# A change to a kernel

A Trainium2 kernel in raw Bass. Each change is traced through the code before it is run; then its result is given, and at the end why.

## The inputs

From the reference program:

~~~python
kernel_name = 'mk_hybrid_d1_jaxref_r8_1a0f43'
~~~

The reference program's inputs, by name, type and shape:

~~~text
L0_attn_a_x: float32 [2, 1024, 256]
L0_attn_a_Wq: float32 [256, 256]
L0_attn_a_Wk: float32 [256, 256]
L0_attn_a_Wv: float32 [256, 256]
L0_attn_a_Wo: float32 [256, 256]
L0_attn_b_attn_norm_w: float32 [256]
L0_attn_b_Wq: float32 [256, 256]
L0_attn_b_Wk: float32 [256, 256]
L0_attn_b_Wv: float32 [256, 256]
L0_attn_b_conv_q: float32 [256, 4]
L0_attn_b_conv_k: float32 [256, 4]
L0_attn_b_conv_v: float32 [256, 4]
L0_attn_b_Wbeta: float32 [32, 256]
L0_attn_b_out_norm_w: float32 [256]
L0_attn_b_Wout: float32 [256, 256]
L0_attn_b_mlp_norm_w: float32 [256]
L0_attn_b_Wgate: float32 [704, 256]
L0_attn_b_Wup: float32 [704, 256]
L0_attn_b_Wdown: float32 [256, 704]
L0_ffn_w_up_q: int32 [1024, 256]
L0_ffn_w_up_scale: float32 [1024, 4]
L0_ffn_b_up: float32 [1024]
L0_ffn_w_up_lora_a: float32 [256, 16]
L0_ffn_w_up_lora_b: float32 [16, 1024]
L0_ffn_w_down_q: int32 [256, 1024]
L0_ffn_w_down_scale: float32 [256, 16]
L0_ffn_b_down: float32 [256]
L0_ffn_w_down_lora_a: float32 [1024, 16]
L0_ffn_w_down_lora_b: float32 [16, 256]
~~~

## The kernel

This version passes the check below. Parts that the changes do not touch are left out, as marked.

~~~python
import concourse.bass as bass
from concourse import mybir
from contextlib import ExitStack
F32 = mybir.dt.float32
BF16 = mybir.dt.bfloat16
I32 = mybir.dt.int32
ACT = mybir.ActivationFunctionType
ALU = mybir.AluOpType
AX = mybir.AxisListType
B, T, D = 2, 1024, 256
H, DK = 32, 8
W = 128
NB = T // W
BT = B * W
KT = D // 128
HH = D // 128
HPH = H // HH
FF = 1024
FT = FF // 128
RANK = 16
QBLK = 64
INTER = 704
IT = (INTER + 127) // 128
TAPS = 4
C = 4
NC_ = W // C
VH = 2
VR = DK // VH
PAIRS_K = [(i, j) for j in range(C - 1) for i in range(j + 1, C)]
KV = DK + VR
PAIRS_Q = [(i, j) for i in range(C) for j in range(i + 1)]
NPK, NPQ = len(PAIRS_K), len(PAIRS_Q)
PIECE_PAIRS = [(0, 0), (0, 1), (1, 0), (1, 1), (0, 2), (2, 0)]
SROWS = DK * len(PIECE_PAIRS)
MROW = SROWS
PADROW = SROWS + 3
BIG = 1e30
LOG_EXP_SET = "natural_log_exp_and_others"
LN_EPS, RMS_EPS, L2_MIN2 = 1e-5, 1e-6, 1e-24
HALF = FT // 2
SUB = 32
SPAN = W + SUB
VE = DK + 1
RING = 3
STEP = 3
AHEAD = 3
PASS1 = [(0, s) for s in range(13, 21)] + [(1, s) for s in range(24, 32)]
DONE_EARLY = 3
HOLD_AT = 10
NEXT_AT = {"rstd": 3, "turn": 6, "queries": 8, "keys": 9, "second": 11, "third": 13}
TURN_AT = 22
UPG = HPH // 2
NG = B * HH
def layer_program(nc, a):
    with ExitStack() as ctx:
        def sb(name, shape, dt=F32):
            return ctx.enter_context(nc.sbuf_tensor(name, shape, dt))
        def sem(name):
            return ctx.enter_context(nc.semaphore(name))
        q_pieces = nc.dram_tensor("q_pieces", (NB, 3, HH, 128, B, W), BF16, kind="Internal").ap()
        k_pieces = nc.dram_tensor("k_pieces", (3, HH, 128, B, W + T), BF16, kind="Internal").ap()
        lane_q = nc.dram_tensor("lane_q", (B, HH, 128, W), F32, kind="Internal").ap()
        lane_k = nc.dram_tensor("lane_k", (B, HH, 128, W), F32, kind="Internal").ap()
        lane_v = nc.dram_tensor("lane_v", (B, HH, 128, W), F32, kind="Internal").ap()
        lane_o = nc.dram_tensor("lane_o", (B, HH, 128, W), F32, kind="Internal").ap()
        ident = sb("ident", [128, 128])
        ones = sb("ones", [128, 128])
        head_sum = sb("head_sum", [128, 128])
        to_lanes = sb("to_lanes", [128, B * HH, 128])
        identb = sb("identb", [128, 128], BF16)
        nidentb = sb("nidentb", [128, 128], BF16)
        edge_mask = sb("edge_mask", [128, 2 * SUB], BF16)
        tri_mask = sb("tri_mask", [128, 2 * W], BF16)
# ... lines 74 to 80 left out
        wgu = sb("wgu", [128, KT, 2 * INTER])
        wdown_b = sb("wdown_b", [128, IT, D])
        norm_w = sb("norm_w", [128, 3, KT])
        conv_w = sb("conv_w", [128, 3, HH, TAPS])
# ... lines 85 to 109 left out
        hid = sb("hid", [128, FT, BT])
        hid_c = sb("hid_c", [128, HALF, BT])
        sqk = sb("sqk", [128, 2, HH * BT])
        conv = sb("conv", [128, 3, HH * BT])
# ... lines 114 to 149 left out
        bank = [ctx.enter_context(nc.psum_tensor(f"bank{i}", [128, 512], F32)) for i in range(8)]
# ... lines 151 to 261 left out
        N_UNITS = B * H // 2
        STACK_DMAS = 2 * len(PIECE_PAIRS) + 1
# ... lines 264 to 302 left out
        def slot(n, g):
            return (n * NG + g) % RING
        def turns(n, g):
            return (n * NG + g) // RING + 1
        @block.sync
        def _(sp):
            def load_x(n):
                if n >= 2:
                    sp.wait_ge(tm_ready, n - 1)
                sp.dma_start(x_next, x_v[n:n + 1].rearrange("n p b d -> (n p) b d")).then_inc(x_loaded, 16)
            def load_residual(n):
                sp.wait_ge(x_used, n + 1)
                sp.dma_start(x_in[:], x_v[n:n + 1].rearrange("n p b d -> (n p) b d")).then_inc(x_again, 16)
# ... lines 316 to 325 left out
            def load_pad(n, r):
                sp.dma_start(k_stack[PADROW:PADROW + 1, r],
                             a["pad_row"][:, n * W:(n + 2) * W].rearrange("a (o t) -> a o t", o=1)
                             .broadcast_to([1, HPH, 2 * W])).then_inc(pad_in[r], 16)
            def next_stacks(n, g):
                sp.wait_ge(scores2, (n * NG + g - RING + 1) * UPG)
                load_stacks(n, g)
                if n == 1 and g < RING:
                    load_pad(1, slot(n, g))
# ... lines 335 to 344 left out
            def load_max(n, g):
                sp.wait_ge(m_copied, n * NG + g + 1)
                for j in range(3):
                    sp.dma_start(q_stack[MROW + j:MROW + j + 1, slot(n, g)], m_rows[j * HPH:(j + 1) * HPH, g % 2, :]
                                 ).then_inc(m_in[slot(n, g)], 16)
            def outputs_out(n):
                sp.wait_ge(o_ready, n + 1)
                sp.dma_start(lane_o.rearrange("b hh (h v) t -> (b hh h) (v t)", v=VR),
                             o_l.rearrange("p v c i -> p (v c i)")).then_inc(o_out, 16)
            def outputs_in(n):
                sp.wait_ge(o_out, n * 16 + 16)
                for hh in range(HH):
                    sp.dma_start(o_t[:, hh], lane_o[:, hh].rearrange("b p t -> p b t")).then_inc(o_in, 16)
# ... lines 358 to 374 left out
            def body(t, scan=True, following=True, front=True):
                n = t + 1
                if following:
                    next_stacks(n, 3)
                if front:
                    pieces_to_dram(t + 2)
                    sp.wait_ge(pieces_out, (t + 2) * 144 + 144)
                    next_stacks(t + 2, 0)
                if following:
                    load_max(n, 3)
                if front:
                    next_stacks(t + 2, 1)
                    next_stacks(t + 2, 2)
                    load_max(t + 2, 0)
                    load_max(t + 2, 1)
                if scan:
                    outputs_out(t)
                    outputs_in(t)
                if front:
                    load_max(t + 2, 2)
                    load_residual(t + 2)
                if following:
                    to_lanes_dma(n, scan)
                if t + 3 < NB:
                    load_x(t + 3)
                if scan:
                    sp.wait_ge(out_ready, t + 1)
                    sp.dma_start(out_v[t:t + 1].rearrange("n p b d -> (n p) b d"), z_c[:]
                                 ).then_inc(out_stored, 16)
# ... lines 404 to 427 left out
            for g in range(DONE_EARLY):
                load_max(0, g)
            body(-1, scan=False)
            for t in range(NB - 2):
                body(t)
            body(NB - 2, front=False)
            body(NB - 1, following=False, front=False)
            sp.wait_ge(out_stored, 16 * NB + 16)
        @block.gpsimd
        def _(pool):
# ... lines 438 to 447 left out
            def done(ins):
                nonlocal steps
                steps += 1
                ins.then_inc(gstep, 1)
                pool.wait_ge(gstep, steps)
            def first_terms(n):
                pool.wait_ge(scanned, n + 1)
                terms_of(pool, slice(0, NC_ // 2)).then_inc(terms_ready, 1)
            def ffn_bias(n):
                pool.wait_ge(x1_ready, n + 1)
                pool.wait_ge(tok_ready, n * 3 + 2)
                for b in range(B):
                    last = pool.tensor_tensor(x1[:, b], x1[:, b], b_dn[:], ALU.add)
                last.then_inc(x1b_ready, 1)
            def residual(n):
                pool.wait_ge(y_ready, n + 1)
                pool.tensor_tensor(x2_c[:], x2_c[:], z_c[:], ALU.add).then_inc(xy_ready, 1)
            def ffn_bias_c(n):
                pool.wait_ge(tok_c_ready, n * 2 + 2)
                for b in range(B):
                    last = pool.tensor_tensor(z_c[:, b], z_c[:, b], b_dn[:], ALU.add)
                last.then_inc(x3b_ready, 1)
            def pair_rows(n):
                pool.wait_ge(pairs_copied, n + 1)
                at = NPK
                for i in range(C):
                    last = pool.tensor_copy(mm_[:, i, 0:i + 1, :], pair_l[:, at:at + i + 1, :])
                    at += i + 1
                last.then_inc(pairs_kept, 1)
            def values_til(n):
                pool.wait_ge(tm_ready, n + 1)
                pool.tensor_copy(first[:, :, :, :, DK], til[:, :, :, DK:KV].rearrange("p c i v -> p c v i")
                                 ).then_inc(til_ready, 1)
            def body(t, scan=True, following=True):
                nonlocal steps
                steps = 0
                if scan:
                    first_terms(t)
                if following:
                    ffn_bias(t + 1)
                if scan:
                    residual(t)
                    ffn_bias_c(t)
                if following:
                    pair_rows(t + 1)
                    values_til(t + 1)
                pool.sem_clear(gstep)
            body(-1, scan=False)
            for t in range(NB - 2):
                body(t)
            body(NB - 2)
            body(NB - 1, following=False)
        @block.scalar
        def _(act):
            nc.scalar.preload_act_table_set(LOG_EXP_SET)
            act.dma_start(wqkv_a[:], a["wqkv_a"].rearrange("(k p) n -> p k n", p=128)).then_inc(early_in, 16)
            act.dma_start(q_up.rearrange("p (k n) -> p k n", k=KT),
                          a["q_up"].rearrange("(k p) n -> p k n", p=128)).then_inc(quant_in, 16)
            act.dma_start(q_dn.rearrange("p (k n) -> p k n", k=FT),
                          a["q_dn"].rearrange("(k p) n -> p k n", p=128)).then_inc(quant_in, 16)
            for half in range(128 // QBLK):
                rows = slice(half * QBLK, (half + 1) * QBLK)
                for scales, name, tiles in ((s_up, "s_up", KT), (s_dn, "s_dn", FT)):
                    src = a[name].rearrange("(k h) n -> h k n", h=128 // QBLK)[half:half + 1]
                    act.dma_start(scales[rows].rearrange("p (k n) -> p k n", k=tiles),
                                  src.broadcast_to([QBLK, tiles, src.shape[2]])).then_inc(quant_in, 16)
            for dst, src in [(lora_a_up, a["lora_a_up"]), (lora_b_dn, a["lora_b_dn"]),
                             (lora_b_up, a["lora_b_up"]), (lora_a_dn, a["lora_a_dn"])]:
                act.dma_start(dst, src).then_inc(lora_in, 16)
            steps = 0
            def done(ins):
                nonlocal steps
                steps += 1
                ins.then_inc(astep, 1)
                act.wait_ge(astep, steps)
            def rsqrt(dst, src, tmp, e, scale):
                done(act.activation(tmp, src, ACT.Ln, bias=eps[:, e:e + 1], scale=scale))
                return act.activation(dst, tmp, ACT.Exp, scale=-0.5)
            def norm_next(n):
                act.wait_ge(vars_next, n + 1)
                rsqrt(rstd[:], mv[:, :, 1], lnv[:], 0, 1.0).then_inc(rstd_next, 1)
            def turn_next(n):
                act.wait_ge(turned_next, n + 1)
                act.copy(feat_c[:].rearrange("p k b t -> p (k b t)"), bank[7][:]).then_inc(feat_next, 1)
            def norm_a(n, k):
                act.wait_ge(vars_ready, n * 2 + k)
                rsqrt(rstd[:], mv[:, :, 1], lnv[:], 0, 1.0).then_inc(rstd_ready, 1)
            def turn_a(n, k):
                act.wait_ge(turned, n * 3 + k)
                act.copy(feat[:].rearrange("p k b t -> p (k b t)"), bank[0][:]).then_inc(feat_ready, 1)
            def turn_c(n, k):
                act.wait_ge(turned_c, n * 2 + k)
                act.copy(feat_c[:].rearrange("p k b t -> p (k b t)"), bank[7][:]).then_inc(feat_c_ready, 1)
            def hold(n):
                act.wait_ge(z_ready, n + 1)
                act.wait_ge(out_stored, n * 16 + 16)
                act.copy(z_c[:], z[:])
                act.copy(x2_c[:], x2[:]).then_inc(held, 1)
            def piece_first(n, s, after_p):
                act.wait_ge(qkv_done, n * 3 + s + 1)
                if after_p and s == 0:
                    act.wait_ge(lanes_out, (n - 1) * 96)
                    act.wait_ge(prod_ready, (n - 1) * HH)
                act.copy(pieces[:, s, 0], bank[6 + s][:]).then_inc(piece1, 1)
            def piece_second(n, s):
                act.wait_ge(rest1, n * 2 + s + 1)
                act.copy(pieces[:, s, 1], bank[6 + s][:]).then_inc(piece2, 1)
            def piece_third(n, s):
                act.wait_ge(rest2, n * 2 + s + 1)
                act.copy(pieces[:, s, 2], bank[6 + s][:]).then_inc(piece3, 1)
            def values_out(n):
                act.wait_ge(qkv_done, n * 3 + 3)
                for b in range(B):
                    last = act.copy(v_ext[:, b, 1, :, 0:DK],
                                    bank[6][:, b * D:(b + 1) * D].rearrange("p (h d) -> p h d", d=DK))
                last.then_inc(v_done, 1)
            def max_rows(n, g):
                act.wait_ge(m_turned, n * NG + g + 1)
                if n * NG + g >= 2:
                    act.wait_ge(m_in[slot(n, g - 2)], turns(n, g - 2) * 48)
                act.copy(m_rows[:, g % 2], max_bank[0:3 * HPH, 0:W]).then_inc(m_copied, 1)
            def exp_of(n, u):
                act.wait_ge(scores2, n * N_UNITS + u + 1)
                act.activation(probs[:, u % 2], score_bank[u % 2][:], ACT.Exp,
                               scale=float(DK) ** -0.5).then_inc(exp_done, 1)
            def out_rows(n, g):
                act.wait_ge(pv_done, n * NG + g + 1)
                if g:
                    act.wait_ge(o_turned, n * NG + g)
                act.copy(o_rows, bank[5][:]).then_inc(o_copied, 1)
            def attention(n, after_c, front):
                for u in range(N_UNITS):
                    exp_of(n, u)
                    if u == HOLD_AT and after_c:
                        hold(n - 1)
                    if front:
# ... lines 584 to 596 left out
                    if u == TURN_AT:
                        max_rows(n, 3)
                    if u and u % UPG == 0:
                        out_rows(n, u // UPG - 1)
                out_rows(n, NG - 1)
# ... lines 602 to 607 left out
            def ffn_start(n):
                norm_a(n, 1)
                turn_a(n, 2)
            def ffn(n, lo, hi):
                for i in range(lo, hi):
                    act.wait_ge(hid_done, n * FT + i + 1)
                    act.activation(hid[:, i, :], bank[1 + i % 2][:, 0:BT], ACT.Relu,
                                   bias=b_up[:, i:i + 1]).then_inc(hid_ready, 1)
# ... lines 616 to 625 left out
            def beta_exp_of(n):
                act.wait_ge(projb_done, n * 4 + 1)
                act.activation(beta_l[:], bank[4][:, 0:W], ACT.Exp, scale=-1.0).then_inc(beta_exp, 1)
            def raw_of(n, s):
                act.wait_ge(projb_done, n * 4 + s + 2)
                for hh in range(HH):
                    last = act.copy(raw[:, s, hh, :, TAPS - 1:],
                                    bank[1 + s][:, hh * BT:(hh + 1) * BT].rearrange("p (b t) -> p b t", b=B))
                last.then_inc(raw_ready, 1)
            def silu_twice(n, s):
                act.wait_ge(conv_ready, n * 3 + s + 1)
                done(act.activation(conv[:, s], conv[:, s], ACT.Silu))
                act.activation(conv[:, s], conv[:, s], ACT.Silu).then_inc(silu_ready, 1)
                if s < 2:
                    act.wait_ge(silu_ready, n * 3 + s + 1)
                    act.activation(sqk[:, s], conv[:, s], ACT.Square).then_inc(sq_ready, 1)
            def l2_norms(n):
                for s in range(2):
                    act.wait_ge(ss_done, n * 2 + s + 1)
                    done(act.activation(sqk[:, s], bank[1 + s][:], ACT.Relu, bias=eps[:, 2:3]))
                    done(act.activation(sqk[:, s], sqk[:, s], ACT.Ln, bias=eps[:, 3:4]))
                    act.activation(sqk[:, s], sqk[:, s], ACT.Exp, scale=-0.5).then_inc(rn_ready, 1)
            def pairs_out(n):
                act.wait_ge(pairs_done, n + 1)
                act.copy(pair_l.rearrange("p a c -> p (a c)"), bank[3][:]).then_inc(pairs_copied, 1)
            def output_squares(n):
                act.wait_ge(o_in, n * 32 + 32)
                act.activation(o_n, o_t, ACT.Square).then_inc(osq_ready, 1)
            def output_rstd(n):
                act.wait_ge(oss_done, n + 1)
                rsqrt(rs_o[:], bank[6][:, 0:BT], rs_o[:], 1, 1.0 / D).then_inc(ors_ready, 1)
            def y_norm(n):
                act.wait_ge(y_ready, n + 1)
                for b in range(B):
                    done(act.activation(sq[:], z_c[:, b], ACT.Square, accum_out=lnv_c[:, b:b + 1]))
                rsqrt(rstd_c[:], lnv_c[:], lnt_c[:], 1, 1.0 / D).then_inc(rstd_c_ready, 1)
                act.wait_ge(rstd_c_ready, n * 2 + 1)
                for b in range(B):
                    last = act.activation(tok_c[:, b], z_c[:, b], ACT.Copy, scale=rstd_c[:, b:b + 1])
                last.then_inc(tok_c_ready, 1)
            def gate_of(n, i):
                m = inner[i][1]
                act.wait_ge(gu_done, n * IT + i + 1)
                if i >= 2:
                    act.wait_ge(act_ready, n * IT + i - 1)
                act.activation(gate[0:m, i % 2], bank[6 + i % 2][0:m, 0:BT], ACT.Silu).then_inc(gate_ready, 1)
            def norm_c(n):
                act.wait_ge(var_c_ready, n + 1)
                rsqrt(rstd_c[:], mv_c[:, :, 1], lnv_c[:], 0, 1.0).then_inc(rstd_c_ready, 1)
            def ffn_c(n, lo, hi):
                for i in range(lo, hi):
                    act.wait_ge(hid_c_done, n * FT + i + 1)
                    if i == HALF:
                        act.wait_ge(ffn_c_half, n + 1)
                    act.activation(hid_c[:, i % HALF, :], bank[6 + i % 2][:, 0:BT], ACT.Relu,
                                   bias=b_up[:, i:i + 1]).then_inc(hid_c_ready, 1)
            def body(t, scan=True, following=True, front=True):
                nonlocal steps
                steps = 0
                n = t + 1
                if scan and not following:
                    hold(t)
                if following:
                    attention(n, scan, front)
                    ffn_start(n)
                    ffn(n, 0, FT)
                if following:
                    norms_z(n)
                    turn_a(n, 3)
                    beta_exp_of(n)
                    raw_of(n, 0)
                    raw_of(n, 1)
                if front:
                    max_rows(t + 2, 2)
                if following:
                    raw_of(n, 2)
                if scan:
                    output_squares(t)
                    output_rstd(t)
                    y_norm(t)
                if scan:
                    turn_c(t, 1)
                if following:
                    silu_twice(n, 0)
                if scan:
                    gate_of(t, 0)
                if following:
                    silu_twice(n, 1)
                if scan:
                    gate_of(t, 1)
                if following:
                    silu_twice(n, 2)
                if scan:
                    for i in range(2, IT):
                        gate_of(t, i)
                nc.scalar.preload_act_table_set(LOG_EXP_SET)
                if following:
                    l2_norms(n)
                if scan:
                    norm_c(t)
                if following:
                    pairs_out(n)
                if scan:
                    turn_c(t, 2)
                    ffn_c(t, 0, FT)
                act.sem_clear(astep)
            act.wait_ge(early_in, 16 * (len(early) + 1))
            norm_next(0)
            turn_next(0)
            for s in range(2):
                piece_first(0, s, False)
            for s in range(2):
                piece_second(0, s)
            for s in range(2):
                piece_third(0, s)
            act.wait_ge(zeroed, 6)
            values_out(0)
            act.wait_ge(weights_in, 16 * (len(plain) + IT))
            for g in range(DONE_EARLY):
                max_rows(0, g)
            act.sem_clear(astep)
            body(-1, scan=False)
            for t in range(NB - 2):
                body(t)
            body(NB - 2, front=False)
            body(NB - 1, following=False, front=False)
        MAX_AT = {4 * AHEAD + STEP * s + STEP - 1: (dn, (DONE_EARLY * UPG + at) % N_UNITS) for at, (dn, s) in enumerate(PASS1)}
        PIECES_AT = {4 * AHEAD + STEP * 21 + k: (0, 3, k) for k in range(4)}
        OUT_AT = {4 * AHEAD + STEP * s + 1: g for g, s in enumerate((11, 19, 27))}
        FRONT_AT = {4 * AHEAD + STEP * s: what for s, what in ((1, "vars"), (3, "apply"))}
        CUTS = (4 * AHEAD + STEP * N_UNITS) // 4, 28, 29, NC_
        @block.vector
        def _(dve):
            steps = 0
            def mark(ins):
                nonlocal steps
                steps += 1
                ins.then_inc(vstep, 1)
                return steps
            def done(ins):
                dve.wait_ge(vstep, mark(ins))
            def flat(x):
                return x[:].rearrange("p b d -> p (b d)")
            def variance(src, st, m_v, ready):
                for b in range(B):
                    last = dve.bn_stats(st[:, b], src[:, b])
                done(last)
                for b in range(B):
                    last = dve.bn_aggr(m_v[:, b], st[:, b])
                last.then_inc(ready, 1)
            def subtract_scale(src, dst, m_v, rs, rs_sem, rs_count):
                dve.wait_ge(rs_sem, rs_count)
                for b in range(B):
                    last = dve.tensor_scalar(dst[:, b], src[:, b], m_v[:, b, 0:1], rs[:, b:b + 1],
                                             ALU.subtract, ALU.mult)
                return last
            def normalise(src, dst, st, m_v, rs, ready, rs_sem, rs_count):
                variance(src, st, m_v, ready)
                return subtract_scale(src, dst, m_v, rs, rs_sem, rs_count)
            def norm_next_vars(n):
                dve.wait_ge(x_loaded, n * 16 + 16)
                variance(x_next, stats, mv, vars_next)
            def norm_next_apply(n):
                subtract_scale(x_next, tok_next, mv, rstd, rstd_next, n + 1).then_inc(tok_next_ready, 1)
            def max_unit(n, u):
                g, v = divmod(u, UPG)
                dve.wait_ge(scores1, n * N_UNITS + u + 1)
                dve.tensor_reduce(mx[:, g, 2 * v:2 * v + 2],
                                  bank[1 + u % 2][:, 0:2 * SPAN].rearrange("p (h k) -> p h k", h=2),
                                  AX.X, ALU.max).then_inc(max_done, 1)
# ... lines 796 to 808 left out
            def max_pieces(n, g):
                before = None
                for step in range(4):
                    before = max_piece(n, g, step, before)
# ... lines 813 to 821 left out
            def first_residual(n):
                dve.wait_ge(wo_done, n + 1)
                dve.wait_ge(x_again, n * 16 + 16)
                done(dve.tensor_tensor(flat(x1), bank[1][:], flat(x_in), ALU.add))
                dve.nop().then_inc(x1_ready, 1)
                variance(x1, stats, mv, vars_ready)
            def first_apply(n):
                subtract_scale(x1, tok, mv, rstd, rstd_ready, n * 2 + 1).then_inc(tok_ready, 1)
# ... lines 830 to 837 left out
            def z_of(n):
                subtract_scale(x2, z, mv, rstd, rstd_ready, n * 2 + 2).then_inc(z_ready, 1)
            def convolve(n, s, front):
                dve.wait_ge(raw_ready, n * 3 + s + 1)
                if front and s == 0:
                    dve.wait_ge(pieces_out, n * 144 + 288)
                for tap in range(TAPS):
# ... lines 845 to 856 left out
            def keep_taps():
                dve.tensor_copy(raw[:, :, :, :, 0:TAPS - 1].rearrange("p s h b t -> p (s h b) t"),
                                raw[:, :, :, :, W:W + TAPS - 1].rearrange("p s h b t -> p (s h b) t"))
            def beta_of(n):
                dve.wait_ge(beta_exp, n + 1)
                done(dve.tensor_scalar(beta_l[:], beta_l[:], 1.0, None, ALU.add))
                dve.reciprocal(beta_l[:], beta_l[:]).then_inc(beta_ready, 1)
            def units(n):
                for s in range(2):
                    dve.wait_ge(rn_ready, n * 2 + s + 1)
                    dve.tensor_tensor(conv[:, s], conv[:, s], sqk[:, s], ALU.mult).then_inc(unit_ready, 1)
            def products(n, hh):
                if hh == 0:
                    dve.wait_ge(unit_ready, n * 2 + 2)
                kk = conv[:, 1, hh * BT:(hh + 1) * BT].rearrange("p (b c i) -> p b i c", b=B, i=C)
                qq = conv[:, 0, hh * BT:(hh + 1) * BT].rearrange("p (b c i) -> p b i c", b=B, i=C)
                at = 0
                for j in range(C - 1):
                    m = C - 1 - j
                    last = dve.tensor_tensor(prodk[:, hh, :, at:at + m, :], kk[:, :, j + 1:C],
                                             kk[:, :, j:j + 1].broadcast_to([128, B, m, NC_]), ALU.mult)
                    at += m
                for i in range(C):
                    m = i + 1
                    last = dve.tensor_tensor(prodk[:, hh, :, at:at + m, :], kk[:, :, 0:m],
                                             qq[:, :, i:i + 1].broadcast_to([128, B, m, NC_]), ALU.mult)
                    at += m
                last.then_inc(prod_ready, 1)
            def til_first(n):
                dve.wait_ge(lanes_in, n * 48 + 48)
                dve.wait_ge(beta_ready, n + 1)
                for src, width, lo in ((k_l, DK, 0), (v_l, VR, DK)):
                    last = dve.scalar_tensor_tensor(
                        out=til[:, :, :, lo:lo + width].rearrange("p c i k -> p k (c i)"), in0=src[:], scalar=-1.0,
                        in1=beta_l[:].rearrange("p (o t) -> p o t", o=1).broadcast_to([128, width, W]),
                        op0=ALU.mult, op1=ALU.mult)
                mark(last)
            def pair_scale(n):
                dve.wait_ge(pairs_copied, n + 1)
                bc = beta_l[:].rearrange("p (c i) -> p i c", i=C)
                at = 0
                for j in range(C - 1):
                    m = C - 1 - j
                    last = dve.scalar_tensor_tensor(out=pair_l[:, at:at + m, :], in0=pair_l[:, at:at + m, :], scalar=-1.0,
                                                    in1=bc[:, j + 1:C], op0=ALU.mult, op1=ALU.mult)
                    at += m
                mark(last)
                done(dve.tensor_copy(state[:, 0, :, :, C], state[:, NC_, :, :, C]))
            def til_column(n, j):
                m = C - 1 - j
                at = PAIRS_K.index((j + 1, j))
                g = pair_l[:, at:at + m, :].rearrange("p i (c o) -> p c i o", o=1).broadcast_to([128, NC_, m, KV])
                done(dve.tensor_tensor(tmp_til[:, :, 0:m], g, til[:, :, j:j + 1].broadcast_to([128, NC_, m, KV]), ALU.mult))
                last = dve.tensor_tensor(til[:, :, j + 1:C], til[:, :, j + 1:C], tmp_til[:, :, 0:m], ALU.add)
                if j == C - 2:
                    mark(last)
                    dve.wait_ge(vstep, steps)
                    dve.nop().then_inc(tm_ready, 1)
                else:
                    done(last)
# ... lines 917 to 933 left out
            def scan(n, lo, hi, following, front):
                kc = k_l[:].rearrange("p k (c i) -> p c k i", i=C)
                if lo == 0:
                    dve.wait_ge(til_ready, n + 1)
                    dve.wait_ge(pairs_kept, n + 1)
                other = None
                for c in range(lo, hi):
                    at = mark(dve.tensor_tensor(
                        first[:, c, :, :, 0:DK],
                        state[:, c, :, :, C].rearrange("p v (o k) -> p v o k", o=1).broadcast_to([128, VR, C, DK]),
                        til[:, c:c + 1, :, 0:DK].broadcast_to([128, VR, C, DK]), ALU.mult))
                    if following:
                        other = between(n + 1, 4 * c, other, front)
                    dve.wait_ge(vstep, at)
                    at = mark(dve.tensor_reduce(u_l[:, c], first[:, c], AX.X, ALU.add))
                    if following:
                        other = between(n + 1, 4 * c + 1, other, front)
                    dve.wait_ge(vstep, at)
                    at = mark(dve.tensor_tensor(
                        state[:, c, :, :, 0:C],
                        u_l[:, c].rearrange("p v (o i) -> p v o i", o=1).broadcast_to([128, VR, DK, C]),
                        kc[:, c:c + 1].broadcast_to([128, VR, DK, C]), ALU.mult))
                    if following:
                        other = between(n + 1, 4 * c + 2, other, front)
                    dve.wait_ge(vstep, at)
                    at = mark(dve.tensor_reduce(state[:, c + 1, :, :, C], state[:, c], AX.X, ALU.add))
                    if following:
                        other = between(n + 1, 4 * c + 3, other, front)
                    dve.wait_ge(vstep, at)
                    if (c + 1) * (DK + 1) >= NC_ // 2 * (DK + C) > c * (DK + 1):
                        dve.nop().then_inc(scanned, 1)
                return other
            def reduce_terms(half):
                cs = slice(half * NC_ // 2, (half + 1) * NC_ // 2)
                return dve.tensor_reduce(o_l[:, :, cs], out_terms, AX.X, ALU.add)
            def first_outputs(n):
                dve.wait_ge(terms_ready, n + 1)
                dve.wait_ge(pairs_kept, n + 1)
                done(reduce_terms(0))
                return mark(terms_of(dve, slice(NC_ // 2, NC_)))
            def second_outputs(terms):
                dve.wait_ge(vstep, terms)
                reduce_terms(1).then_inc(o_ready, 1)
# ... lines 977 to 984 left out
            def y_of(n):
                dve.wait_ge(wout_done, n + 1)
                dve.wait_ge(held, n + 1)
                dve.tensor_tensor(flat(z_c), bank[6][:], flat(z_c), ALU.add).then_inc(y_ready, 1)
            def act_of(n, i):
                m = inner[i][1]
                dve.wait_ge(gate_ready, n * IT + i + 1)
                if i == HALF:
                    dve.wait_ge(mlp_half, n + 1)
                dve.tensor_tensor(hid_c[0:m, i % HALF], bank[6 + i % 2][0:m, BT:2 * BT], gate[0:m, i % 2],
                                  ALU.mult).then_inc(act_ready, 1)
            def third_residual(n):
                dve.wait_ge(mlp_done, n + 1)
                dve.wait_ge(xy_ready, n + 1)
                for b in range(B):
                    last = dve.tensor_tensor(z_c[:, b], bank[5][:, b * D:(b + 1) * D], x2_c[:, b], ALU.add)
                done(last)
                variance(z_c, stats_c, mv_c, var_c_ready)
            def third_apply(n):
                subtract_scale(z_c, tok_c, mv_c, rstd_c, rstd_c_ready, n * 2 + 2).then_inc(tok_c_ready, 1)
            def result(n):
                dve.wait_ge(ffn_c_done, n + 1)
                dve.wait_ge(x3b_ready, n + 1)
                for b in range(B):
                    last = dve.tensor_tensor(z_c[:, b], bank[5][:, b * D:(b + 1) * D], z_c[:, b], ALU.add)
                last.then_inc(out_ready, 1)
            def body(t, has_scan=True, following=True, front=True):
                nonlocal steps
                steps = 0
                n = t + 1
                if has_scan:
                    scan(t, AHEAD, CUTS[0], following, front)
                else:
                    other = None
                    for at in range(4 * AHEAD, 4 * CUTS[0]):
                        other = between(n, at, other, front)
                if front:
# ... lines 1022 to 1028 left out
                if front:
                    for u in range(UPG + 4, 2 * UPG):
                        max_unit(t + 2, u)
                    max_pieces(t + 2, 1)
                if has_scan:
                    scan(t, CUTS[0], CUTS[1], False, False)
                if following:
                    first_residual(n)
                if has_scan:
                    scan(t, CUTS[1], CUTS[2], False, False)
                if following:
                    first_apply(n)
                if has_scan:
                    scan(t, CUTS[2], CUTS[3], False, False)
                    terms = first_outputs(t)
                if following:
                    second_residual(n, has_scan)
                if front:
                    max_unit(t + 2, 2 * UPG)
                    max_unit(t + 2, 2 * UPG + 1)
                if following:
                    z_of(n)
                if front:
                    for u in range(2 * UPG + 2, 3 * UPG):
                        max_unit(t + 2, u)
                if has_scan:
                    second_outputs(terms)
                if front:
                    max_pieces(t + 2, 2)
                if following:
                    beta_of(n)
                if following:
                    convolve(n, 0, front)
                    convolve(n, 1, front)
                if has_scan:
                    output_norm(t)
                if following:
                    convolve(n, 2, front)
                    keep_taps()
                if has_scan:
                    y_of(t)
                    act_of(t, 0)
                    act_of(t, 1)
                    act_of(t, 2)
                if has_scan:
                    act_of(t, 3)
                if has_scan:
                    for i in range(HALF, IT):
                        act_of(t, i)
                if following:
                    units(n)
                if following:
                    products(n, 0)
                if has_scan:
                    third_residual(t)
                if following:
                    products(n, 1)
                if has_scan:
                    third_apply(t)
                if following:
                    til_first(n)
                    pair_scale(n)
                    for j in range(C - 1):
                        til_column(n, j)
                    scan(n, 0, AHEAD, False, False)
                if has_scan:
                    result(t)
                dve.sem_clear(vstep)
            dve.nop().then_inc(x_used, 1)
            dve.nop().then_inc(out_stored, 16)
            dve.wait_ge(early_in, 16 * (len(early) + 1))
            norm_next_vars(0)
            dve.tensor_scalar(nidentb[:], ident[:], -1.0, None, ALU.mult).then_inc(nident_ready, 1)
            norm_next_apply(0)
            dve.wait_ge(zeroed, 6)
            dve.wait_ge(consts_in, 16 * len(consts))
            dve.wait_ge(pad_out, 16 * 3 * HH)
            dve.tensor_scalar(q_stack[:], q_stack[:], stack_cols[:, 0:1], None, ALU.add).then_inc(stack_init, 1)
            done(dve.memset(k_stack[:], 0.0))
            dve.tensor_scalar(k_stack[:], k_stack[:], stack_cols[:, 1:2], None, ALU.add).then_inc(stack_init, 1)
            dve.wait_ge(consts_in, 16 * len(consts))
            dve.tensor_copy(identb[:], ident[:])
            dve.tensor_copy(edge_mask[:], edge_mask_f)
            dve.tensor_copy(tri_mask[:], tri_mask_f).then_inc(consts_cast, 1)
            dve.wait_ge(quant_in, 16 * (2 + 2 * (128 // QBLK)))
            dve.scalar_tensor_tensor(out=w_up[:].rearrange("p k n -> p (k n)"), in0=q_up, scalar=-7.5,
                                     in1=s_up, op0=ALU.add, op1=ALU.mult)
            dve.scalar_tensor_tensor(out=w_dn[:].rearrange("p k n -> p (k n)"), in0=q_dn, scalar=-7.5,
                                     in1=s_dn, op0=ALU.add, op1=ALU.mult).then_inc(dequantised, 1)
            dve.wait_ge(dequantised, 1)
            dve.wait_ge(lora_prod, 1)
            for k in range(KT):
# ... lines 1121 to 1123 left out
            for k in range(FT // 2):
                w = w_dn[:, 2 * k:2 * k + 2, :].rearrange("p a n -> p (a n)")
                dve.tensor_tensor(w, w, bank[4 + k][:], ALU.add).then_inc(lora_added, 1)
            dve.wait_ge(weights_in, 16 * (len(plain) + IT))
            for k in range(KT):
                for w, i in ((wqkv_b[:, k], 0), (wbeta[:, k], 0), (wout_b[:, k], 1), (wgu[:, k], 2)):
# ... lines 1130 to 1135 left out
            dve.sem_clear(vstep)
            body(-1, has_scan=False)
            for t in range(NB - 2):
                body(t)
            body(NB - 2, front=False)
            body(NB - 1, following=False, front=False)
        @block.tensor
        def _(pe):
            f = feat[:].rearrange("p k b t -> p k (b t)")
            fc = feat_c[:].rearrange("p k b t -> p k (b t)")
            def turn(src, dst_bank):
                for k in range(KT):
                    for b in range(B):
                        at = (k * B + b) * W
                        last = pe.transpose(dst_bank[:, at:at + W], src[:, b, k * 128:(k + 1) * 128], ident[:])
                return last
            def turn_a(n, k):
                pe.wait_ge(tok_ready, n * 3 + k)
                turn(tok, bank[0]).then_inc(turned, 1)
                pe.wait_ge(feat_ready, n * 3 + k)
            def turn_next(n):
                pe.wait_ge(tok_next_ready, n + 1)
                turn(tok_next, bank[7]).then_inc(turned_next, 1)
            def turn_c(n, k):
                pe.wait_ge(tok_c_ready, n * 2 + k)
                turn(tok_c, bank[7]).then_inc(turned_c, 1)
            def to_tokens(dst, src, w, tiles):
                for b in range(B):
                    for k, m in tiles:
                        last = pe.matmul(dst[:, b * D:(b + 1) * D], src[0:m, k, b * W:(b + 1) * W],
                                         w[0:m, k, :], start=(k == 0), stop=(k == tiles[-1][0]))
                return last
            def to_tokens_c(w, tiles, final):
                for b in range(B):
                    for k, m in tiles:
                        last = pe.matmul(bank[5][:, b * D:(b + 1) * D], hid_c[0:m, k % HALF, b * W:(b + 1) * W],
                                         w[0:m, k, :], start=(b == 0 and k == 0), stop=(k == final),
                                         skip_group_check=True)
                return last
            def queries_keys(n, s):
                if s == 0:
                    pe.wait_ge(feat_next, n + 1)
                for hh in range(HH):
                    for k in range(KT):
                        last = pe.matmul(bank[6 + s][:, hh * BT:(hh + 1) * BT],
                                         wqkv_a[:, k, s * D + hh * 128:s * D + (hh + 1) * 128],
                                         fc[:, k], start=(hh == 0 and k == 0), stop=(k == KT - 1),
                                         skip_group_check=True)
                last.then_inc(qkv_done, 1)
            def leave_out(n, s, j, piece, rest):
                pe.wait_ge(piece, n * 2 + s + 1)
                pe.matmul(bank[6 + s][:], nidentb[:], pieces[:, s, j], start=False, stop=True,
                          skip_group_check=True).then_inc(rest, 1)
            def values_in(n, b):
                for k in range(KT):
                    last = pe.matmul(bank[6][:, b * D:(b + 1) * D], feat_c[:, k, b, :],
                                     wqkv_a[:, k, 2 * D:3 * D], start=(k == 0), stop=(k == KT - 1))
                if b == B - 1:
                    last.then_inc(qkv_done, 1)
            def scores_max(n, u):
                g, v = divmod(u, UPG)
                r = slot(n, g)
                if v == 0:
                    pe.wait_ge(stacks_in[r], turns(n, g) * 16 * STACK_DMAS)
                    if n == 0 and g < RING:
                        pe.wait_ge(pad_in[r], 16)
                    elif n == 1 and g < RING:
                        pe.wait_ge(pad_in[r], 32)
                    if g == DONE_EARLY and n:
                        pe.wait_ge(rn_ready, n * 2)
                if n or u >= 2:
# ... lines 1207 to 1209 left out
                for e in range(2):
                    pe.matmul(edges[:, :, e * W:e * W + SUB], identb[:],
                              edge_mask[:, e * SUB:(e + 1) * SUB].rearrange("p (o s) -> p o s", o=1)
                              .broadcast_to([128, 2, SUB]), start=(e == 0), stop=False, skip_group_check=True)
                for hp in range(2):
                    for s in range(W // SUB):
# ... lines 1216 to 1329 left out
            def ffn_down(n):
                pe.wait_ge(hid_ready, n * FT + FT)
                to_tokens(bank[3], hid, w_dn, [(k, 128) for k in range(FT)]).then_inc(ffn_done, 1)
# ... lines 1333 to 1340 left out
            def delta_in(n, front):
                for s in range(3):
                    if s == 2 and front:
                        turn_max(n + 1, 2)
                    for hh in range(HH):
# ... lines 1346 to 1350 left out
            def square_sums(n):
                for s in range(2):
                    pe.wait_ge(raw_ready, n * 3 + s + 1)
                    pe.wait_ge(sq_ready, n * 2 + s + 1)
                    pe.matmul(bank[1 + s][:], head_sum[:], sqk[:, s], start=True, stop=True).then_inc(ss_done, 1)
            def pairs(n):
                pe.wait_ge(raw_ready, n * 3 + 3)
                for hh in range(HH):
                    pe.wait_ge(prod_ready, n * HH + hh + 1)
                    for b in range(B):
                        g = b * HH + hh
                        last = pe.matmul(bank[3][:], to_lanes[:, g], prodk[:, hh, b].rearrange("p a c -> p (a c)"),
                                         start=(hh == 0 and b == 0), stop=(hh == HH - 1 and b == B - 1))
                last.then_inc(pairs_done, 1)
            def output_sums(n, front):
                pe.wait_ge(osq_ready, n + 1)
                if front:
                    pe.wait_ge(v_done, n + 3)
                    pe.wait_ge(m_copied, (n + 2) * NG + DONE_EARLY)
                for hh in range(HH):
                    last = pe.matmul(bank[6][:, 0:BT], ones[:], o_n[:, hh].rearrange("p b t -> p (b t)"),
                                     start=(hh == 0), stop=(hh == HH - 1))
                last.then_inc(oss_done, 1)
            def output_product(n):
                pe.wait_ge(on_ready, n + 1)
                pe.wait_ge(ors_ready, n + 1)
                to_tokens(bank[6], o_n.rearrange("p k b t -> p k (b t)"), wout_b,
                          [(k, 128) for k in range(KT)]).then_inc(wout_done, 1)
            def gate_up(n, i):
                m = inner[i][1]
                if i == 0:
                    pe.wait_ge(feat_c_ready, n * 2 + 1)
                    pe.wait_ge(y_ready, n + 1)
                if i >= 2:
                    pe.wait_ge(act_ready, n * IT + i - 1)
                for g in range(2):
                    for k in range(KT):
                        last = pe.matmul(bank[6 + i % 2][0:m, g * BT:(g + 1) * BT],
                                         wgu[:, k, g * INTER + 128 * i:g * INTER + 128 * i + m],
                                         fc[:, k], start=(k == 0), stop=(k == KT - 1))
                last.then_inc(gu_done, 1)
            def mlp_down(n, half, following):
                if half == 0:
                    if following:
                        pe.wait_ge(beta_exp, n + 2)
                    pe.wait_ge(act_ready, n * IT + HALF)
                    to_tokens_c(wdown_b, inner[:HALF], IT - 1).then_inc(mlp_half, 1)
                else:
                    pe.wait_ge(act_ready, n * IT + IT)
                    to_tokens_c(wdown_b, inner[HALF:], IT - 1).then_inc(mlp_done, 1)
            def ffn_c_up(n, lo, hi):
                for i in range(lo, hi):
                    if i == 0:
                        pe.wait_ge(feat_c_ready, n * 2 + 2)
                    if i >= 2:
                        pe.wait_ge(hid_c_ready, n * FT + i - 1)
                    for k in range(KT):
                        last = pe.matmul(bank[6 + i % 2][:, 0:BT], w_up[:, k, i * 128:(i + 1) * 128],
                                         fc[:, k], start=(k == 0), stop=(k == KT - 1))
                    last.then_inc(hid_c_done, 1)
            def ffn_c_down(n, half):
                pe.wait_ge(hid_c_ready, n * FT + (half + 1) * HALF)
                to_tokens_c(w_dn, [(k, 128) for k in range(half * HALF, (half + 1) * HALF)], FT - 1
                            ).then_inc((ffn_c_half, ffn_c_done)[half], 1)
            def body(t, scan=True, following=True, front=True):
                n = t + 1
                if following:
                    attention(n, scan, front)
                    ffn_up(n, 0, HALF, front)
                    ffn_up(n, HALF, FT, front)
                    ffn_down(n)
                if front:
                    for v in range(2 * UPG, DONE_EARLY * UPG):
                        scores_max(t + 2, v)
                if following:
                    turn_a(n, 3)
                    beta_in(n, front)
                    delta_in(n, front)
                if scan:
                    output_sums(t, front)
                    output_product(t)
                if scan:
                    turn_c(t, 1)
                    for i in range(IT):
                        gate_up(t, i)
                if following:
                    square_sums(n)
                if scan:
                    mlp_down(t, 0, following)
                    mlp_down(t, 1, following)
                if following:
                    pairs(n)
                if scan:
                    turn_c(t, 2)
                    ffn_c_up(t, 0, HALF + 2)
                    ffn_c_down(t, 0)
                    ffn_c_up(t, HALF + 2, FT)
                    ffn_c_down(t, 1)
            pe.wait_ge(early_in, 16 * (len(early) + 1))
            turn_next(0)
            queries_keys(0, 0)
            queries_keys(0, 1)
            pe.wait_ge(nident_ready, 1)
            for s in range(2):
                leave_out(0, s, 0, piece1, rest1)
            for s in range(2):
                leave_out(0, s, 1, piece2, rest2)
            pe.wait_ge(piece3, 2)
            values_in(0, 0)
            values_in(0, 1)
            pe.wait_ge(v_done, 1)
            pe.wait_ge(lora_in, 64)
            for k in range(KT):
                for c in range(2):
                    pe.matmul(bank[2 * k + c][:], lora_a_up[:, k * 128:(k + 1) * 128],
                              lora_b_up[:, c * 512:(c + 1) * 512], start=True, stop=True)
            for k in range(FT):
                last = pe.matmul(bank[4 + k // 2][:, (k % 2) * D:(k % 2 + 1) * D],
                                 lora_a_dn[:, k * 128:(k + 1) * 128], lora_b_dn, start=True, stop=True)
# ... lines 1470 to 1476 left out
            for g in range(DONE_EARLY):
                turn_max(0, g)
            body(-1, scan=False)
            for t in range(NB - 2):
                body(t)
            body(NB - 2, front=False)
            body(NB - 1, following=False, front=False)
def kernel(**inputs):
    import numpy as np
# ... lines 1486 to 1528 left out
    ar["eps"] = np.tile(np.array([[LN_EPS, RMS_EPS, -L2_MIN2, L2_MIN2, 1, -1]], np.float32), (128, 1))
# ... lines 1530 to 1532 left out
    ar["zero_rows"] = np.zeros((3, HPH, W), ml_dtypes.bfloat16)
    nc = bacc.Bacc("TRN2", target_bir_lowering=False, num_devices=1)
    arrays, aps = {}, {}
    for name, v in ar.items():
        v = np.ascontiguousarray(v)
        arrays[f"in_{name}"] = v
        aps[name] = nc.dram_tensor(f"in_{name}", v.shape, mybir.dt.from_np(v.dtype), kind="ExternalInput").ap()
    aps["out"] = nc.dram_tensor("out_x", (B, T, D), F32, kind="ExternalOutput").ap()
# ... lines 1541 to 1544 left out
~~~

## The check

Each version is built for the chip and then run in the instruction-level simulator with its race detector on. The run must end, and the outputs must be finite and agree with the reference within bounds. A version can fail by a data race, a semaphore race, a deadlock, NaN or inf, wrong values, a read of memory that it has not written, or a refusal by the build. The simulator fills memory that was never written with NaN and refuses most reads of bytes that still belong to an earlier tile. The race detector takes semaphore waits and drains, with what follows from them, as order. Queue order serves between TensorE's matmuls and transposes, except in the row-tile case below; on another engine it does not order a compute instruction's write after an earlier compute instruction's read, whatever the distance. It also counts as data races, when nothing orders them, two engines on one PSUM bank and 32-partition quadrant, reads included; two matmuls from different row tiles of one tiling mode into one bank and quadrant; and two Pool instructions in which different Q7 cores both read or both write the same 16 partitions, the cores being counted from each operand's start partition. A wait on an engine's compute instruction covers its earlier compute instructions. Most reads of SBUF or PSUM bytes last written under another tensor's name are refused, padding included.

## Change 1, to the kernel above

~~~diff
--- before.py
+++ after.py
@@ -42,8 +42,8 @@
 SPAN = W + SUB
 VE = DK + 1
 RING = 3
-STEP = 3
-AHEAD = 3
+STEP = 2
+AHEAD = 12
 PASS1 = [(0, s) for s in range(13, 21)] + [(1, s) for s in range(24, 32)]
 DONE_EARLY = 3
 HOLD_AT = 10
@@ -702,29 +702,24 @@
                 if scan:
                     output_squares(t)
                     output_rstd(t)
+                if following:
+                    for s in range(3):
+                        silu_twice(n, s)
+                nc.scalar.preload_act_table_set(LOG_EXP_SET)
+                if following:
+                    l2_norms(n)
+                if scan:
                     y_norm(t)
-                if scan:
                     turn_c(t, 1)
-                if following:
-                    silu_twice(n, 0)
-                if scan:
                     gate_of(t, 0)
-                if following:
-                    silu_twice(n, 1)
-                if scan:
                     gate_of(t, 1)
                 if following:
-                    silu_twice(n, 2)
+                    pairs_out(n)
                 if scan:
                     for i in range(2, IT):
                         gate_of(t, i)
-                nc.scalar.preload_act_table_set(LOG_EXP_SET)
-                if following:
-                    l2_norms(n)
-                if scan:
+                    nc.scalar.preload_act_table_set(LOG_EXP_SET)
                     norm_c(t)
-                if following:
-                    pairs_out(n)
                 if scan:
                     turn_c(t, 2)
                     ffn_c(t, 0, FT)
@@ -1067,30 +1062,34 @@
                     keep_taps()
                 if has_scan:
                     y_of(t)
+                if following:
+                    units(n)
+                    products(n, 0)
+                    products(n, 1)
+                if has_scan:
                     act_of(t, 0)
                     act_of(t, 1)
-                    act_of(t, 2)
-                if has_scan:
-                    act_of(t, 3)
+                if following:
+                    til_first(n)
+                    pair_scale(n)
+                for j in range(HALF):
+                    if has_scan and j + 2 < HALF:
+                        act_of(t, 2 + j)
+                    if following and j < C - 1:
+                        til_column(n, j)
                 if has_scan:
                     for i in range(HALF, IT):
                         act_of(t, i)
                 if following:
-                    units(n)
-                if following:
-                    products(n, 0)
+                    scan(n, 0, 2, False, False)
                 if has_scan:
                     third_residual(t)
                 if following:
-                    products(n, 1)
+                    scan(n, 2, 4, False, False)
                 if has_scan:
                     third_apply(t)
                 if following:
-                    til_first(n)
-                    pair_scale(n)
-                    for j in range(C - 1):
-                        til_column(n, j)
-                    scan(n, 0, AHEAD, False, False)
+                    scan(n, 4, AHEAD, False, False)
                 if has_scan:
                     result(t)
                 dve.sem_clear(vstep)
@@ -1429,17 +1428,19 @@
                 if scan:
                     output_sums(t, front)
                     output_product(t)
+                if following:
+                    square_sums(n)
                 if scan:
                     turn_c(t, 1)
-                    for i in range(IT):
+                    gate_up(t, 0)
+                    gate_up(t, 1)
+                if following:
+                    pairs(n)
+                if scan:
+                    for i in range(2, IT):
                         gate_up(t, i)
-                if following:
-                    square_sums(n)
-                if scan:
                     mlp_down(t, 0, following)
                     mlp_down(t, 1, following)
-                if following:
-                    pairs(n)
                 if scan:
                     turn_c(t, 2)
                     ffn_c_up(t, 0, HALF + 2)
~~~

### Trace

1. The diff, hunk by hunk.
   - Constants: `STEP` 3 to 2 and `AHEAD` 3 to 12. These reach `MAX_AT`, `PIECES_AT`, `OUT_AT`, `FRONT_AT`, `CUTS` and the chunk ranges of `scan`, so `state`, `first`, `u_l`.
   - ACT `body`: the three `silu_twice`, a table preload and `l2_norms` move before `y_norm`; `pairs_out` moves after `gate_of(t, 1)`; a second preload stands before `norm_c`. Touches `conv`, `sqk`, `pair_l`, banks 1 to 3, 6, 7.
   - DVE `body`: `units`, `products`, `til_first`, `pair_scale`, `til_column` move up among the `act_of` calls; the early scan is split into 0..2, 2..4, 4..`AHEAD` around `third_residual` and `third_apply`.
   - PE `body`: `square_sums` moves before `turn_c(t, 1)`; `pairs` between `gate_up(t, 1)` and `gate_up(t, 2)`.
   - No hunk touches Pool or SP.

2. Constants by number. `CUTS` was (12+96)//4 = 27 and becomes (48+64)//4 = 28, giving 28, 28, 29, 32. Thus `scan(t, 12, 28)`, an empty `scan(t, 28, 28)`, then 28..29 and 29..32: every chunk 0..31 is covered once with the early 0..12. The `scanned` nop fires where `(c+1)*9 >= 192 > c*9`, which is c = 21 only, inside 12..28. One increment per block remains.

3. Do the schedule dictionaries collide? `MAX_AT` keys are 48+2s+1: 75..89 for s = 13..20 and 97..111 for s = 24..31. `OUT_AT` keys are 71, 87, 103. Keys 87 and 103 now stand in both, where before the residues modulo 3 kept them apart. `PIECES_AT` is 90..93 and `FRONT_AT` 50 and 54. What happens on a shared key depends on `between`, which is left out, so nothing is concluded from it.

4. The ACT, DVE and PE moves for a middle block, t = 0, n = 1. ACT's `l2_norms(1)` waits `ss_done` 3 and 4; PE issues `square_sums(1)` right after `output_product(0)`, waiting `sq_ready`, which ACT raises in `silu_twice` before that. Then DVE's `y_of(0)` needs `wout_done`, whose PE instruction precedes `square_sums`. `units(1)` needs `rn_ready` 4, from `l2_norms`, which no longer waits on `y_norm`. This chain progresses.

5. Does moving `pairs` make a cycle with the gates? PE `pairs(1)` waits `prod_ready` 3 and 4; DVE's `products` stand before `act_of(0, 0)` and need only `unit_ready` 4. PE has already issued `gate_up` 0 and 1, so ACT's `gate_of` 0 and 1 proceed, then `pairs_out(1)` gets `pairs_done`. DVE performs `act_of` 0 and 1, then `til_first` and `pair_scale`, whose `pairs_copied` 2 comes from that `pairs_out`. `gate_up(0, 2)` waits `act_ready` 1, already given. The loop `for j in range(HALF)` runs `act_of` 2 and `til_column` 0, `act_of` 3 and `til_column` 1, then `til_column` 2, then nothing: all columns and acts occur once. `til_first` also waits `lanes_in` from SP; `to_lanes_dma` is left out, so its own waits are not shown. Otherwise this part closes.

6. PSUM on the moved work: `square_sums` writes banks 1 and 2, `pairs` bank 3, the gates banks 6 and 7, `mlp_down` bank 5. `l2_norms` reads banks 1 and 2 after `ss_done`; `pairs_out` reads bank 3 after `pairs_done`. These moved accesses do not share a bank with the gates.

7. Now the early scan. The new DVE order is `scan(n, 0, 2, ...)`, `third_residual(t)`, `scan(n, 2, 4, ...)`, `third_apply(t)`, `scan(n, 4, AHEAD, ...)`. With lo == 0 the scan opens with `dve.wait_ge(til_ready, n + 1)` and `dve.wait_ge(pairs_kept, n + 1)`. Who raises these? `values_til` and `pair_rows`, both on Pool: `til_ready` from the `first[..., DK]` copy and `pairs_kept` from the `mm_` copies.

8. Pool's order in `body(t)` is unchanged: `first_terms(t)`, `ffn_bias(t + 1)`, `residual(t)`, `ffn_bias_c(t)`, `pair_rows(t + 1)`, `values_til(t + 1)`. The call `ffn_bias_c(t)` starts with `pool.wait_ge(tok_c_ready, n * 2 + 2)`. Each block raises `tok_c_ready` twice: once in ACT's `y_norm` and once in DVE's `third_apply`.
   The wait therefore needs this block's `third_apply`. The Trainium skill's PSUM page gives GpSimdE a strict FIFO queue, so `pair_rows` behind that wait cannot overtake it.

9. First trips. For t = -1, `scan` is False on Pool: only `ffn_bias(0)`, `pair_rows(0)`, `values_til(0)` run, leaving `pairs_kept` = 1 and `til_ready` = 1. DVE's `scan(0, 0, 2)`, `scan(0, 2, 4)` and `scan(0, 4, 12)` pass. No hang here.
   For t = 0, n = 1: DVE stops at `til_ready` >= 2. Pool reaches `ffn_bias_c(0)` and needs `tok_c_ready` >= 2; `y_norm(0)` has brought it to 1. The second increment is `third_apply(0)`, behind DVE's stopped scan. Pool never reaches `pair_rows(1)` or `values_til(1)`, so `til_ready` stays 1.

10. Can another line open it? `til_ready` and `pairs_kept` have no other producer among the printed lines, and Pool's omitted part precedes `done`, outside the printed body. Formerly `third_apply(t)` preceded the whole early scan, so Pool was released first. The cycle is DVE `scan(1, 0, 2)` on Pool `values_til(1)`, behind Pool `ffn_bias_c(0)`, on DVE `third_apply(0)`, behind the same scan. Timing cannot alter it.

11. Weighing. The chunk coverage, gate chain and moved banks hold on the printed lines; the key collisions at 87 and 103 rest on unseen code. The cycle of steps 8 to 10 is certain on every schedule in the first block with both `scan` and `following`. The forecast is that the run stops in block t = 0, with DVE and Pool waiting on each other.

Verdict before the run: it deadlocks (chance of passing: 3 in 100).

### Result

The version deadlocked.

~~~text
DeadlockException: Deadlock detected!
simulate(): machine quiescent with 54 timeline(s) still parked — deadlock:
  core 0 I-1734: parked on SemWait { wait: SyncWait { sync_type: semaphore, id: 197, ant_name: Some("var_c_ready"), wait_mode: sem_ge_imm, wait_value: Some(1), wait_reg: None }, receive_overhead_ns: 8 }
  core 0 I-362: parked on SemWait { wait: SyncWait { sync_type: semaphore, id: 212, ant_name: Some("out_ready"), wait_mode: sem_ge_imm, wait_value: Some(1), wait_reg: None }, receive_overhead_ns: 0 }
  core 0 I-4239: parked on SemWait { wait: SyncWait { sync_type: semaphore, id: 183, ant_name: Some("til_ready"), wait_mode: sem_ge_imm, wait_value: Some(2), wait_reg: None }, receive_overhead_ns: 11 }
[cut]
~~~

## Trying a fix

Steps 8 to 10 found it: `til_ready` at 2 is DVE's `scan(1, 0, 2)`, while Pool waits in `ffn_bias_c(0)`. `var_c_ready` 1 (ACT `norm_c(0)`) and `out_ready` 1 (SP) follow. The message is cut. Pool must serve the scan first; the DVE interleaving can stay.

~~~diff
--- before.py
+++ after.py
@@ -488,8 +488,9 @@
                 if scan:
                     residual(t)
-                    ffn_bias_c(t)
                 if following:
                     pair_rows(t + 1)
                     values_til(t + 1)
+                if scan:
+                    ffn_bias_c(t)
                 pool.sem_clear(gstep)
             body(-1, scan=False)
~~~

`pair_rows` and `values_til` now wait only on `pairs_copied` and `tm_ready`, both raised ahead of the early scan, so DVE reaches `third_apply` and then frees `ffn_bias_c`. Counts stay the same. `products` follow the old block's terms, which orders the rewrites of `mm_` and `first`. Remaining risks are the shared keys 87 and 103 in the left-out `between`, buffers sharing memory in left-out lines, and a race from twelve early chunks. Chance of passing: 72 in 100.

The patched version passed the check.

The pass confirms the cure: Pool's copies no longer sit behind `ffn_bias_c(t)`, and the split early scan stays. It gives up only the bias add's place ahead of the copies. "Pool must serve the scan first" holds only while the split stays, since `third_apply(t)` before the whole scan would also release Pool. No other printed place needs mending. The patched version was not run on a chip.

## Why change 1 failed

The deciding rule comes from the code: waits in program order that form a cycle cannot be met on any timing. The Trainium skill's hang page lists unsatisfiable semaphore waits as a cause of hangs, so a chip would hang too (not run).

Before the change, `third_apply(t)` preceded the whole early scan on DVE and released Pool first.

The trace in hindsight. Steps 7 to 10 decided it and hold.

Step 3 left open the shared keys 87 and 103, resting on the unprinted `between`; the patched version has the same keys and passes. Step 5 also left `to_lanes_dma` open. The pass settles both for the simulator only.

To carry over. When a consumer's block is moved ahead of another block on its engine, walk each producer engine's queue and check that no wait standing before the producing instruction needs, directly or through another engine, a signal from the block now left behind.
